# A change to a kernel

A Trainium2 kernel in Tile for eight cores. Each change is traced through the code before it is run; then its result is given, and at the end why.

## The inputs

From the reference program:

~~~python
kernel_name = 'mk_conv_preact_d1_conv_nhwc256_de0d3d'
~~~

The reference program's inputs, by name, type and shape, before any split over the cores:

~~~text
x: bfloat16 [4, 64, 64, 256]
L0_conv_coarse: bfloat16 [4, 32, 32, 256]
L0_conv_attend_w: bfloat16 [256, 256]
L0_conv_select_w: bfloat16 [256, 256]
L0_conv_offset_w: bfloat16 [512, 512]
L0_conv_om_w: bfloat16 [3, 3, 512, 216]
L0_conv_om_b: bfloat16 [216]
L0_conv_dcn_w: bfloat16 [3, 3, 256, 256]
L0_conv_dcn_b: bfloat16 [256]
~~~

## The kernel

This version passes the check below. Parts that the changes do not touch are left out, as marked.

~~~python
from contextlib import ExitStack
import ml_dtypes
import numpy as np
import concourse.bass as bass
import concourse.tile as tile
from concourse import mybir
from concourse.libnrt import (
    PhysicalAddress,
    get_dma_mask_from_physical,
    logical_to_physical_core_id,
)
BF = mybir.dt.bfloat16
F32 = mybir.dt.float32
U16 = mybir.dt.uint16
ALU = mybir.AluOpType
ACTF = mybir.ActivationFunctionType
PSUM = bass.MemoryType.PSUM
SP = mybir.EngineType.SP
POOL = mybir.EngineType.Pool
H = W = 64
C = 256
NG, NK = 8, 9
GK = NG * NK
HALF_ROWS = 32
TROWS, TCOLS = 50, 42
REACH = 8
WROWS = 24
WIN = WROWS * TCOLS
IDX_MAX = 22 * TCOLS + 40
FCOLS = 66
FMAX = 64 * FCOLS + 64
MAGIC = 12582912.0
NBLK = 8
OMS = 216 // 8
UPC = 6 * 64 + 6 * 32
def input_shard_spec():
    b = ("core_a", "core_b")
    return {
        "x": (b, None, None, None),
        "L0_conv_coarse": (b, None, None, None),
        "L0_conv_om_w": (None, None, None, ("core_a", "core_b", "hbm")),
    }
def _consts():
    bf = ml_dtypes.bfloat16
    p = np.arange(128)
    eye = np.eye(128, dtype=np.float32)
    perm = (p[:, None] == ((p % 8) * 16 + p // 8)[None, :]).astype(np.float32)
    mats = np.concatenate([eye, -TCOLS * perm, -perm, -eye], axis=1).astype(bf)
    hx = np.zeros((32, 64), np.float32)
    for u in range(64):
        i = u // 2
        o = i - 1 if u % 2 == 0 else i + 1
        hx[i, u] += 0.75
        hx[min(max(o, 0), 31), u] += 0.25
    def up_matrix(shift, lo, hi, first):
        m = np.zeros((4, 32, 6, 64), np.float32)
        n = np.zeros((4, 32, 6, 32), np.float32)
        for j in range(6):
# ... lines 59 to 61 left out
            i = u // 2
            o = i - 1 if u % 2 == 0 else i + 1
            if lo == 0:
                o = min(max(o, 0), 31)
            for row, wt in ((i, 0.75), (o, 0.25)):
                m[row - first, :, j, :] += wt * hx
# ... lines 68 to 74 left out
    ups[1, 1] = up_matrix(32 + 27, 0, 64, 28)
    ups = np.concatenate([np.stack([mid, mid])[:, None], ups], axis=1)
    ups = ups.transpose(0, 2, 1, 3).reshape(2, 128, 3 * UPC).astype(bf)
    tab = np.zeros((2, 128, 20), np.float32)
    for h in range(2):
# ... lines 80 to 86 left out
        for blk in range(8):
            rb, s = blk // 2, blk % 2
            start = 32 * h + 8 * rb + ky - REACH
            colbase = -1 if s == 0 else 23
            tab[h, :, 12 + blk] = IDX_MAX - ((63 - start) * TCOLS + 63 - colbase)
    grp = (p[:, None] // 8 == p[None, :] // 8).astype(np.float32) / (8.0 * H * W)
    kc = np.zeros((1, 216), np.float32)
    for ch in range(144):
        k = (ch // 2) % 9
        kc[0, ch] = (k // 3 - 1) if ch % 2 == 0 else (k % 3 - 1)
    hup = np.zeros((4, 32, 3, 2, 4, 32), np.float32)
    for kx in range(3):
# ... lines 99 to 113 left out
def kernel(tc, ins, outs):
    nc = tc.nc
    V, A, P, T, S = nc.vector, nc.scalar, nc.gpsimd, nc.tensor, nc.sync
# ... lines 117 to 128 left out
    recv = nc.dram_tensor("recv", [4, H, W, C], BF, kind="Internal")
    recv_far = nc.dram_tensor("recv_far", [4, H, W, C], BF, kind="Internal")
    iscr = [nc.dram_tensor(f"iscr{b}", [GK, 16, 32], U16, kind="Internal") for b in range(NBLK)]
    spid = S.partition_id()
    h = S.snap(spid % 2)
    with ExitStack() as top:
        const = top.enter_context(tc.tile_pool(name="const", bufs=1))
        wk = top.enter_context(tc.tile_pool(name="wk", bufs=1))
        wp3 = top.enter_context(tc.tile_pool(name="wp3", bufs=1))
        psp = top.enter_context(tc.tile_pool(name="psp", bufs=1, space=PSUM))
        mats = const.tile([128, 512], BF, name="mats")
        ident, mrow, mcol, nident = [mats[:, 128 * i : 128 * i + 128] for i in range(4)]
        tab = const.tile([128, 20], F32, name="tab")
        brow = const.tile([128, 216], BF, name="brow")
        ones = const.tile([128, 128], BF, name="ones")
        dcnb = const.tile([128, 2], BF, name="dcnb")
        sel = const.tile([128, 2, C], BF, name="sel")
        tabs = [
            const.tile([128, TROWS, TCOLS, 2], BF, name="tabL"),
            const.tile([128, TROWS, TCOLS, 2], BF, name="tabR"),
        ]
        Wf = const.tile([128, 2, 8, 2 * 9 * OMS], BF, name="Wf")
        Wd = const.tile([128, 9, 2, C], BF, name="Wd")
        xs = const.tile([128, 3, 2, 2, 34, 32], BF, name="xs")
        cv = const.tile([128, 2, 34, 32], BF, name="cv")
        zs = const.tile([128, 8, 8, 3, OMS], BF, name="zs")
        hup = const.tile([128, 3, 2, 128], BF, name="hup")
        fcx = const.tile([128, 16, C], BF, name="fcx")
        small = const.tile([128, 64], F32, name="small")
        bcast = const.tile([128, 4, 128], BF, name="bcast")
        reach = const.tile([128, 2 * NBLK], F32, name="reach")
        reachs = const.tile([128, 8, 1], F32, name="reachs")
        reach1 = const.tile([128, 1], F32, name="reach1")
        far = const.tile([128, 1], BF, name="far")
        farn = const.tile([128, 1], mybir.dt.int32, name="farn")
        def bank(name="ps"):
            return psp.tile([128, 512], F32, name=name, tag="ps", bufs=3)
        def dpbank():
            return psp.tile([128, 512], F32, name="z", tag="dp", bufs=2)
        def zhalf(q, half, z, eng=A):
            n = 0
            for c in range(2):
                for ky in range(3):
                    l = cv[:, c, 4 * q + ky : 4 * q + ky + 4, :].rearrange("p r c -> p (r c)")
                    w0 = (c * 9 + 3 * ky) * OMS
                    T.matmul(
                        z[:, 0 : 12 * OMS],
                        l,
                        Wf[:, 1, 4 * half : 4 * half + 4, w0 : w0 + 3 * OMS],
                        start=n == 0,
                        stop=n == 5,
                    )
                    n += 1
            (A.copy if eng is A else V.tensor_copy)(zs[:, q, 4 * half : 4 * half + 4].rearrange("p r k m -> p (r k m)"), z[:, 0 : 12 * OMS])
        def zquad(q):
            for half in range(2):
                zhalf(q, half, bank("z"))
        def conv_tile(b, t, om, mid=None):
            rb, s = b // 2, b % 2
            o = om[:, t, 0:216]
# ... lines 189 to 199 left out
        def new_om():
            return psp.tile([128, 2, 256], F32, name="om", tag="om", bufs=2)
        class Prep:
            def __init__(self, b, om, whole=None):
                self.b, self.om, self.whole = b, om, whole
            def farthest(self):
                for i in range(2):
                    past = wk.tile([128, 2, 144], BF, name="past")
                    A.activation(
                        past[:],
                        self.om[:, :, 0:144],
                        ACTF.Relu,
                        bias=small[:, 40:41],
                        scale=1.0 - 2 * i,
                        accum_out=reach[:, 2 * self.b + i : 2 * self.b + i + 1],
                    )
            def coords_u(self, t):
                b, om = self.b, self.om
                rb, s = b // 2, b % 2
                if t == 0:
                    self.u = wk.tile([128, 2, 2, GK], F32, name="u")
                uv = self.u[:].rearrange("p t y (k g) -> p t k g y", g=NG)
                q = om[:, t, 0:144].rearrange("p (g k y) -> p k g y", k=NK, y=2)
                A.activation(uv[:, t, :, :, 0], q[:, :, :, 0], ACTF.Relu, bias=tab[:, 2 * rb + t : 2 * rb + t + 1])
                A.activation(uv[:, t, :, :, 1], q[:, :, :, 1], ACTF.Relu, bias=tab[:, 8 + s : 9 + s])
            def coords_v(self):
                self.v = wk.tile([128, 2, 2, GK], F32, name="v")
                A.activation(self.v[:], self.u[:], ACTF.Relu, bias=small[:, 32:33], scale=-1.0)
                self.m = wk.tile([128, 2, GK], BF, name="m")
                A.activation(
                    self.m[:].rearrange("p t (k g) -> p t k g", g=NG),
                    self.om[:, :, 144:216].rearrange("p t (g k) -> p t k g", k=NK),
                    ACTF.Sigmoid,
                )
            def coords(self):
                self.coords_u(0)
                self.coords_u(1)
                self.coords_v()
            def round(self):
                r = self.r = wk.tile([128, 2, 2, GK], F32, name="r")
                V.tensor_scalar(r[:], self.v[:], -0.5, MAGIC, ALU.add, ALU.add)
                self.nn = wk.tile([128, 2, 2, GK], BF, name="nn")
                A.activation(self.nn[:], r[:], ACTF.Identity, bias=small[:, 33:34])
            def index(self):
                b, nn, row = self.b, self.nn, mrow
                origin, top = tab[0:GK, 12 + b : 13 + b], 35
                if self.whole is not None:
                    row, origin, top = self.whole, small[0:GK, 39:40], 37
                ip = bank("ip")
                for t in range(2):
# ... lines 250 to 252 left out
                sidx = wk.tile([GK, 16, 16], F32, name="sidx")
                A.activation(
                    sidx[:],
                    ip[0:GK, 0:256].rearrange("p (l h) -> p l h", h=16),
                    ACTF.Relu,
                    bias=origin,
                    scale=-1.0,
                )
                self.ixt = wk.tile([GK, 16, 2, 16], U16, name="ixt")
                for y in range(2):
                    A.activation(
                        self.ixt[:, :, y], sidx[:], ACTF.Relu, bias=small[0:GK, top + y : top + y + 1], scale=-1.0
                    )
            def index_store(self, q=S):
                q.dma_start(out=iscr[self.b][:], in_=self.ixt[:].rearrange("e l y i -> e l (y i)"))
            def index_direct(self, n):
                self.ix = wk.tile([128, NK, 32], U16, name="ix", bufs=2)
                for k in range(n):
                    S.dma_start(
                        out=self.ix[:, k, :], in_=self.ixt[NG * k : NG * k + NG].rearrange("g l y i -> g l (y i)")
                    )
            def index_load(self, lo=0):
                if lo == 0:
                    self.ix = wk.tile([128, NK, 32], U16, name="ix", bufs=2)
                S.dma_start(
                    out=self.ix[:, lo:], in_=iscr[self.b][NG * lo :].rearrange("(k g) l i -> (g l) k i", g=NG)
                )
            def frac(self):
                self.fr = wk.tile([128, 2, 2, GK], BF, name="fr")
                V.scalar_tensor_tensor(self.fr[:], self.r[:], -MAGIC, self.v[:], ALU.add, ALU.subtract)
            def wy0(self):
                self.wy = wk.tile([128, 2, 2, GK], BF, name="wy")
                V.tensor_tensor(self.wy[:, :, 0], self.m[:], self.fr[:, :, 0], ALU.mult)
            def wy1(self):
                V.tensor_tensor(self.wy[:, :, 1], self.m[:], self.wy[:, :, 0], ALU.add)
            def w40(self):
                self.w4 = wk.tile([128, 2, 2, 2, GK], BF, name="w4")
                fx = self.fr[:, :, 1].unsqueeze(2).broadcast_to([128, 2, 2, GK])
                V.tensor_tensor(self.w4[:, :, 0], self.wy[:], fx, ALU.mult)
            def w41(self):
                V.tensor_tensor(self.w4[:, :, 1], self.wy[:], self.w4[:, :, 0], ALU.add)
            def weights(self):
                self.frac()
                self.wy0()
                self.wy1()
                self.w40()
                self.w41()
            def weights_t(self, y):
                wp = bank("wp")
                for xx in range(2):
                    for t in range(2):
                        o = wp[0:GK].rearrange("p (n x) -> p n x", x=2)[:, 128 * t : 128 * t + 128, xx]
                        T.matmul(o, self.w4[:, t, xx, y], nident if xx != y else ident, start=True, stop=True)
                return wp
            def weights_c(self, y, wp, copy=A.copy):
                if y == 0:
                    self.wT = wk.tile([GK, 2, 512, 2], BF, name="wT", bufs=2)
                copy(self.wT[:, y], wp[0:GK].unsqueeze(2).broadcast_to([GK, 512, 2]))
            def weights_tc(self, copy=A.copy):
                self.weights_c(0, self.weights_t(0), copy)
                self.weights_c(1, self.weights_t(1))
        def load_x(b):
            for t in range(2):
                r = 8 * (b // 2) + 4 * t
                S.dma_start(
                    out=fcx[:, 2 * b + t, :],
                    in_=x[0, bass.ds(h * 32 + r, 4), 32 * (b % 2) : 32 * (b % 2) + 32, :],
                )
        preps = {}
        w3s = {}
        def new_w3(j):
            w3s[j] = wp3.tile([128, 3, 2048], BF, name="w3", bufs=3)
            return w3s[j]
        def load_w(j, taps=None):
            b, k3 = j // 3, j % 3
            if b >= NBLK:
                return
            w3 = w3s[j] if taps else new_w3(j)
            wT = preps[b].wT
            for kk in taps or range(2 if j in by_pe else 3):
                k = 3 * k3 + kk
                S.dma_start(
                    out=w3[:, kk],
                    in_=wT[NG * k : NG * k + NG]
                    .rearrange("g y n d -> g (y n d)")
                    .unsqueeze(1)
                    .broadcast_to([NG, 16, 2048]),
                )
        by_pe = (14, 15, 17, 18, 19, 20, 21, 22, 23)
        def expand(j, sel=None, kk=2, copy=A.copy):
            if sel is None and j not in by_pe:
                return
            for y in range(2):
                wp = bank("wx")
                l = bcast[0:GK, j % 3 if sel is None else sel, :]
                T.matmul(wp[:], l, preps[j // 3].wT[:, y, 0:512, 0], start=True, stop=True)
                (A.copy if y else copy)(
                    w3s[j][:, kk, 1024 * y : 1024 * y + 1024].rearrange("p (n d) -> p n d", d=2),
                    wp[:].unsqueeze(2).broadcast_to([128, 512, 2]),
                )
        with ExitStack() as st:
            sp = st.enter_context(tc.tile_pool(name="start", bufs=1))
            attw = sp.tile([128, 2, C], BF, name="attw")
            offx = sp.tile([128, 2, 512], BF, name="offx")
            offc = sp.tile([128, 2, 512], BF, name="offc")
            omw = sp.tile([128, 9, 4 * OMS], BF, name="omw")
            wmine = sp.tile([128, 2, 2 * 9 * OMS], BF, name="wmine")
            selT = sp.tile([128, 2, C], BF, name="selT")
            grp = sp.tile([128, 128], F32, name="grp")
            mfb = sp.tile([128, 2], BF, name="mfb")
            part = sp.tile([128, 4], F32, name="part")
            parts = sp.tile([128, 8, 4], F32, name="parts")
            picked = sp.tile([128, 4, 8], F32, name="picked")
            pair = sp.tile([128, 8], F32, name="pair")
            xo = sp.tile([128, 16, 258], BF, name="xo")
            xh = sp.tile([128, C], BF, name="xh")
            sp.tile([128, 2480], BF, name="pad")
            xT = sp.tile([128, 2, 34, W], BF, name="xT")
            dg = sp.tile([128, 2, 128], F32, name="dg")
            AT = sp.tile([128, 4, 512], BF, name="AT")
            sp.tile([128, 2304], BF, name="pad2")
            cg = sp.tile([128, 3, C], BF, name="cg")
            ups = sp.tile([128, 2, UPC], BF, name="ups")
            cgs = {g: cg[:, g, :] for g in range(3)}
            upm = {v: ups[:, v] for v in range(2)}
            manual = tc.manual_schedule(
                engines={mybir.EngineType.PE, mybir.EngineType.DVE, SP, mybir.EngineType.Activation, POOL}
            )
            st.enter_context(manual)
            V.memset(ones[:], 1.0)
            V.memset(brow[:], 0.0)
            V.memset(small[:, 32:33], 65.0)
            V.memset(small[:, 33:34], -MAGIC)
            V.memset(small[:, 40:41], 1.0 - REACH)
            V.memset(small[:, 22:24], -0.5)
            V.memset(small[:, 35:36], float(IDX_MAX))
            V.memset(small[:, 36:37], float(IDX_MAX + TCOLS))
            V.memset(xo[:, :, 0:1], 1.0)
            V.memset(xo[:, :, 257:258], 1.0)
            P.memset(xs[:, 0, :, 0, :, 0:1], 0.0)
            P.memset(xs[:, 2, :, 1, :, 31:32], 0.0)
            P.memset(tabs[0][:, :, 0, :], 0.0)
            P.memset(tabs[1][:, :, 41, :], 0.0)
            offw = ins["L0_conv_offset_w"]
            first_row = [(11, 0), (14, 0), (16, 1), (16, 4), (16, 7), (16, 10), (15, 13), (12, 16), (9, 19)]
            def load_coarse(g):
                mul, off = first_row[g]
                S.dma_start(
                    out=cgs[g],
                    in_=coarse[0, bass.ds(h * mul + off, 4), :, :].rearrange("r w c -> (r w) c"),
                )
            def load_ups(v):
                S.dma_start(
                    out=upm[v],
                    in_=ups_d[bass.ds(h, 1), :, v * UPC : v * UPC + UPC].rearrange("o p n -> (o p) n"),
                )
# ... lines 409 to 415 left out
            for j in range(2):
                S.dma_start(out=xo[:, 8 * j : 8 * j + 8, 1:257], in_=xown[:, 8 * j : 8 * j + 8, :])
            A.activation(small[:, 34:35], small[:, 32:33], ACTF.Sigmoid)
            load_coarse(1)
            load_ups(1)
# ... lines 421 to 436 left out
            for m in range(4):
                ps = bank()
                for f in range(2):
                    T.matmul(ps[:, 0:256], offx[:, f, m:512:4], selT[:, f, :], start=f == 0, stop=f == 1)
                (A.copy if m % 2 else V.tensor_copy)(AT[:, m, 0:256], ps[:, 0:256])
            with tc.collective(replica_groups=group, shared_outs=[Wf[:], parts[:]], sems=3) as wcc:
                for half in range(2):
                    if half == 1:
                        for m in range(4):
                            ps = bank()
# ... lines 447 to 450 left out
                            if m % 2:
                                A.mul(AT[:, m, 256:512], ps[:, 0:256], 2.0)
                            else:
                                V.tensor_scalar(AT[:, m, 256:512], ps[:, 0:256], 2.0, None, ALU.mult)
                    for c in range(2):
                        kt = 2 * half + c
                        ps = bank()
                        for m in range(4):
# ... lines 459 to 464 left out
                            )
                        (A.copy if c else V.tensor_copy)(
                            wmine[:, half, c * 9 * OMS : (c + 1) * 9 * OMS], ps[:, 0 : 9 * OMS]
                        )
                    wcc.remote_dma_broadcast_einops(
                        Wf[:, half], wmine[:, half], remote_sem=wcc.sems[half], repeat="R p f -> S p R f"
                    )
                def table_mm(g, tags=("ps", "ps")):
                    v = {1: 1, 6: 2}.get(g, 0)
                    nr = 6 if g < 8 else 2
                    msk = tab[:, 10:11] if g == 0 else tab[:, 11:12] if g >= 7 else None
                    res = []
                    for c in range(2):
                        ps = psp.tile([128, 512], F32, name="ps", tag=tags[c], bufs={"ps": 3, "dp": 2, "f": 1}[tags[c]])
                        T.matmul(ps[:, 0 : nr * 64], cgs[g][:, c:C:2], upm[v][:, 0 : nr * 64], start=True, stop=True)
                        res.append((6 * g, nr, c, ps[:, 0 : nr * 64].rearrange("p (r w) -> p r w", w=W), msk))
                    return res
                def columns(s, res, eng):
                    for r0, nr, c, psv, msk in res:
                        o = tabs[s][:, r0 : r0 + nr, 1 - s : 42 - s, c]
                        i = psv[:, :, 23 * s : 23 * s + 41]
                        if msk is not None:
                            (eng.mul if eng is A else eng.tensor_scalar_mul)(o, i, msk)
                        else:
                            (eng.copy if eng is A else eng.tensor_copy)(o, i)
                def table(g, eng):
                    res = table_mm(g)
                    columns(0, res, A)
                    columns(1, res, eng)
                def vertical(g, ps=None):
                    v = {1: 1, 6: 2}.get(g, 0)
                    r0 = 6 * g - 8
                    lo = max(-r0, 0)
                    ps = ps or bank()
                    for c in range(2):
                        T.matmul(ps[:, 192 * c : 192 * c + 192], cgs[g][:, c:C:2], upm[v][:, 384:UPC], start=True, stop=True)
                    A.copy(
                        cv[:, :, r0 + lo : r0 + 6, :],
                        ps[:, 0:384].rearrange("p (t r w) -> p t r w", t=2, w=32)[:, :, lo:6, :],
                    )
                gram = [psp.tile([128, 512], F32, name=f"gram{c}", tag="dp", bufs=2) for c in range(2)]
                def stats(t, i, first, last):
                    T.matmul(gram[0][:, 0:129], t[:, i, 1:129], t[:, i, 0:129], start=first, stop=last)
                    T.matmul(gram[1][:, 0:129], t[:, i, 129:257], t[:, i, 129:258], start=first, stop=last)
# ... lines 509 to 515 left out
                for i2 in range(8):
# ... lines 517 to 528 left out
                    for c in range(2):
                        (A.copy if c else V.tensor_copy)(
                            xT[:, c, 4 * i2 + 1 : 4 * i2 + 5, :],
                            ps[:, c * 256 : c * 256 + 256].rearrange("p (r w) -> p r w", w=W),
# ... lines 533 to 537 left out
                for c in range(2):
                    V.tensor_reduce(part[:, 2 + c : 3 + c], dg[:, c], axis=mybir.AxisListType.X, op=ALU.add)
                wcc.remote_dma_broadcast_einops(parts[:], part[:], remote_sem=wcc.sems[2], repeat="R p f -> S p R f")
                vertical(1)
                vertical(2)
                dg2 = sp.tile([128, 2, 128], F32, name="dg")
# ... lines 544 to 552 left out
            S.dma_start(out=bcast[:], in_=bc_d[:, :, :])
            for half in (1, 0):
                wcc.wait_inc(wcc.sems[half], 16, acquire=[Wf[:, half]])
            wcc.wait_inc(wcc.sems[2], 16, acquire=[parts[:]])
            table(0, V)
# ... lines 558 to 567 left out
            )
            V.tensor_reduce(small[:, 0:4], picked[:], axis=mybir.AxisListType.X, op=ALU.add)
            pst = psp.tile([128, 2, C], F32, name="pst", tag="f", bufs=1).rearrange("p t c -> p (t c)")
            T.matmul(pst[:, 0:4], grp[:], small[:, 0:4], start=True, stop=True)
            mg, ex2 = small[:, 4:6], small[:, 6:8]
            zhalf(0, 1, zb[1])
            zhalf(1, 0, zb[2])
            V.tensor_copy(small[:, 4:8], pst[:, 0:4])
            var, rstd, mf, sg = small[:, 8:10], small[:, 10:12], small[:, 12:14], small[:, 14:16]
            sc, nb = small[:, 16:18], small[:, 18:20]
            V.tensor_tensor(var, mg, mg, ALU.mult)
            V.tensor_tensor(var, ex2, var, ALU.subtract)
            V.tensor_scalar(var, var, 1e-5, None, ALU.add)
            P.tensor_tensor(rstd, var, small[:, 22:24], ALU.pow)
            V.scalar_tensor_tensor(mf, small[:, 0:2], 1.0 / (H * W), mg, ALU.mult, ALU.subtract)
            V.tensor_tensor(mfb[:], mf, rstd, ALU.mult)
            for o in range(2):
                for c in range(2):
                    T.matmul(pst[:, 4 + o : 5 + o], attw[:, c, o * 128 : o * 128 + 128], mfb[:, c : c + 1], start=c == 0, stop=c == 1)
            A.activation(sg, pst[:, 4:6], ACTF.Sigmoid)
            zhalf(1, 1, zb[3])
            om0, om1 = new_om(), new_om()
            p0, p1 = preps[0], preps[1] = Prep(0, om0), Prep(1, om1)
            V.scalar_tensor_tensor(sc, sg, 1.0, rstd, ALU.add, ALU.mult)
            V.scalar_tensor_tensor(nb, mg, -1.0, sc, ALU.mult, ALU.mult)
            def normalized(s, c, lo, hi, eng):
                for kx in (1, 0, 2):
                    a = 32 * s + kx - 1
                    a0, a1 = max(a, 0), min(a + 32, 64)
                    o = xs[:, kx, c, s, lo:hi, a0 - a : a1 - a]
                    i = xT[:, c, lo:hi, a0:a1]
                    if eng is A:
                        A.activation(o, i, ACTF.Identity, bias=nb[:, c : c + 1], scale=sc[:, c : c + 1])
                    else:
                        eng.tensor_scalar(o, i, sc[:, c : c + 1], nb[:, c : c + 1], ALU.mult, ALU.add)
                if lo == 0 or hi == 34:
                    row, msk = (0, 10) if lo == 0 else (33, 11)
                    hv = xs[:, :, c, s, row, :]
                    if eng is A:
                        A.mul(hv, hv, tab[:, msk : msk + 1])
                    else:
                        eng.tensor_scalar(hv, hv, tab[:, msk : msk + 1], None, ALU.mult)
            normalized(0, 0, 0, 6, V)
            normalized(0, 1, 0, 6, A)
# ... lines 612 to 622 left out
            t2 = table_mm(2)
            t3 = table_mm(3, ("dp", "dp"))
            columns(1, t2, V)
            p0.coords()
# ... lines 627 to 634 left out
            p0.weights_tc(V.tensor_copy)
            new_w3(0)
            load_w(0, (1, 2))
            expand(0, 3, 0, V.tensor_copy)
            p0.index_load(3)
            load_w(1)
            for g in (3, 4):
                vertical(g, dpbank())
# ... lines 643 to 645 left out
            conv_tile(1, 1, om1)
            V.tensor_copy(small[:, 24:26], dcnb[:])
            p1.coords()
            columns(1, t4, A)
            load_w(2)
        with ExitStack() as st:
            gp = st.enter_context(tc.tile_pool(name="gp", bufs=1, reuse_waits="tile"))
            depth = 3
            def gather(b, k3, whole=None):
                rb, s = b // 2, b % 2
                g3 = gp.tile([128, 3, 2048], BF, name="g3", bufs=depth)
                for kk in range(3):
                    k = 3 * k3 + kk
                    if whole is None:
                        r0 = (8 * rb + k // 3) * TCOLS
                        words = tabs[s][:].rearrange("p r c e -> p (r c e)").bitcast(F32)[:, r0 : r0 + WIN]
                    else:
                        words = whole[:].rearrange("p r c e -> p (r c e)").bitcast(F32)
                    P.indirect_copy(
                        g3[:, kk].bitcast(F32).rearrange("p (n e) -> p n e", e=2),
                        words.rearrange("p (n e) -> p n e", e=2),
                        preps[b].ix[:, k, :],
                        True,
                    )
                return g3
            def blend(g3, w3, mode, then=(), tapwise=False, pool=False):
                then = dict(then)
                s3 = gp.tile([128, 3, 1024], BF, name="s3", bufs=depth)
                def rows(lo, hi, o, eng=V):
                    eng.tensor_tensor(o[:, lo:hi, 0:1024], g3[:, lo:hi, 0:1024], g3[:, lo:hi, 1024:2048], ALU.add)
                for kk in range(3):
                    V.tensor_tensor(g3[:, kk], g3[:, kk], w3[:, kk], ALU.mult)
                    if tapwise:
                        rows(kk, kk + 1, s3)
                    if kk in then:
                        then[kk]()
                if not tapwise:
                    if pool:
                        rows(2, 3, s3, P)
                    rows(0, 2 if mode == 3 or pool else 3, g3 if mode == 2 else s3)
                if 3 in then:
                    then[3]()
                if mode == 2:
                    gv = g3[:, :, 0:1024].rearrange("p k (n x e) -> p k n x e", x=2, e=2)
                    o = s3[:, :, 0:512].rearrange("p k (n e) -> p k n e", e=2)
                    V.tensor_tensor(o, gv[:, :, :, 0], gv[:, :, :, 1], ALU.add)
                n = {1: 2, 2: 1, 3: 2}[mode]
                src = [(s3[:, kk], n) for kk in range(3)]
                if mode == 3:
                    src[2] = (g3[:, 2], 4)
                return src
            def dcn(dp, src, k3):
                for kk in range(3):
                    tap(dp, src[kk], 3 * k3 + kk)
            def tap(dp, src, k, ts=(0, 1)):
                if isinstance(dp, list):
                    for t in ts:
                        pixels(dp[t], src, k, 128 * t, 128 * t + 128)
                else:
                    pixels(dp, src, k, 0, 256)
            def pixels(dp, src, k, lo, hi):
                s, n = src
                px = s[:, 0 : 512 * n].rearrange("p (y n x e) -> p y n x e", y=max(n // 2, 1), n=256, e=2)
                for e in range(2):
                    for half in range(2):
                        for i in range(n):
                            T.matmul(
                                dp[:, half, 0 : hi - lo],
                                Wd[:, k, e, half * 128 : half * 128 + 128],
                                px[:, i // 2, lo:hi, i % 2, e],
                                start=(k + e + half + i == 0),
                                stop=(k == 8 and e == 1 and half == 1 and i == n - 1),
                            )
            def relu(dp, n=C, split=0):
                rr = [wk.tile([128, C], BF, name=f"rr{half}", bufs=2) for half in range(2)]
                for half in range(2):
                    bias = small[:, 24 + half : 25 + half]
                    if split:
                        V.tensor_scalar(rr[half][:, 0:n], dp[:, half, 0:n], bias, 0.0, ALU.add, ALU.max)
                    else:
                        A.activation(rr[half][:, 0:n], dp[:, half, 0:n], ACTF.Relu, bias=bias)
                return rr
            def base(b, f, ts=(0, 1)):
                rb, s = b // 2, b % 2
                for i, t in enumerate(ts):
                    r = 8 * rb + 4 * t + 1
                    for c in range(2):
                        l = xs[:, 1, c, s, r : r + 4, :].rearrange("p r c -> p (r c)")
                        T.matmul(f[:, i], l, sel[:, c, :], start=i + c == 0, stop=False)
                    T.matmul(f[:, i], ident, fcx[:, 2 * b + t, :], start=False, stop=False)
                return f
            def finish(b, f, rr, ts=(0, 1)):
                n = len(ts)
                for i in range(n):
                    for half in range(2):
                        T.matmul(
                            f[:, i, half * 128 : half * 128 + 128],
                            rr[half][:, 128 * i : 128 * i + 128],
                            ident,
                            start=False,
                            stop=i + half == n,
                        )
                A.copy(fcx[:, 2 * b + ts[0] : 2 * b + ts[0] + n], f[:, 0:n])
            def rect(dram, bi, h0, b, ts):
                r, s = 32 * h0 + 8 * (b // 2) + 4 * ts[0], b % 2
                return dram[bi, r : r + 4 * len(ts), 32 * s : 32 * s + 32, :].rearrange(
                    "(t r) w c -> r w t c", t=len(ts)
                )
            def rows_of(dram, b, ts):
                r, s = 8 * (b // 2) + 4 * ts[0], b % 2
                return dram[:].rearrange("b (h r) w c -> (b h) r w c", h=2)[
                    1:8, r : r + 4 * len(ts), 32 * s : 32 * s + 32, :
                ]
            def copy_out(blocks):
                for arm in tc.SwitchCoreId([POOL], n=128):
                    if arm.logical % 8 == 0:
                        for b in blocks:
                            P.dma_start(out=rows_of(out, b, (0, 1)), in_=rows_of(recv, b, (0, 1)))
            def send(cc, j, blocks, late=(), recv=recv, ts=(0, 1)):
                for arm in tc.SwitchCoreId([POOL], n=128):
                    me = arm.logical % 8
                    root = arm.logical - me
                    if me == 0:
                        if j == 0:
                            cc.wait_entry_barrier(synchronizes=[recv[:]])
                        total = sum(
                            bin(get_dma_mask_from_physical(logical_to_physical_core_id(root + q), arm.pa.phys)).count("1")
                            for q in range(1, 8)
                        )
                        if blocks:
                            cc.wait_inc(cc.sems[j], total * len(blocks), acquire=[rows_of(recv, b, ts) for b in blocks])
                        for b in late:
                            P.dma_start(out=rows_of(out, b, ts), in_=rows_of(recv, b, ts))
                        continue
                    phys = logical_to_physical_core_id(root)
                    pa = PhysicalAddress.from_phys(phys)
                    mask = get_dma_mask_from_physical(arm.pa.phys, phys)
                    for b in blocks:
                        cc.remote_dma(
                            rect(recv, me // 2, me % 2, b, ts),
                            fcx[:, 2 * b + ts[0] : 2 * b + ts[-1] + 1, :],
                            remote_sem=cc.sems[j],
                            pid=pa.pnc,
                            routing_id=pa.rid,
                            dma_engine_mask=mask,
                        )
                for b in blocks:
                    for t in ts:
                        r = 8 * (b // 2) + 4 * t
                        S.dma_start(out=out[0, r : r + 4, 32 * (b % 2) : 32 * (b % 2) + 32, :], in_=fcx[:, 2 * b + t, :])
# ... lines 796 to 798 left out
            with tc.collective(replica_groups=group, shared_outs=[recv[:], reachs[:]], sems=10) as cc:
                with tc.manual_schedule(engines=engines):
                    last = None
                    load_x(0)
                    nsent = 0
                    ahead = {}
                    def gathered(b, k3):
                        for j in range(3 * b + k3, min(3 * b + k3 + 3, 3 * NBLK)):
                            if j not in ahead:
                                ahead[j] = gather(j // 3, j % 3)
                        return ahead[3 * b + k3]
                    for b in range(NBLK):
                        dp = psp.tile([128, 2, C], F32, name="dp", tag="dp", bufs=2)
                        if b == NBLK - 1:
                            dp = [dp, psp.tile([128, 2, C], F32, name="dp", tag="dp", bufs=2)]
                        nxt = None
                        prv = preps.get(b + 1)
                        mode = {0: (1, 2, 1), 1: (1, 2, 2), 2: (1, 2, 2), 3: (1, 2, 1), 6: (1, 3, 1)}.get(b, (1, 1, 1))
                        g3 = gathered(b, 0)
                        if b == 0:
                            prv = None
                            s3 = blend(g3, w3s[0], 1, {1: p1.round, 2: p1.weights}, True)
                            om = new_om()
# ... lines 822 to 830 left out
                        def mid():
                            if last:
                                finish(*last)
                            if prv:
                                wps.append(prv.weights_t(0))
                            if b == 0:
                                p1.weights_tc()
                        if b + 2 < NBLK:
                            conv_tile(b + 2, 1, om, mid)
                            nxt = preps[b + 2] = Prep(b + 2, om)
                            nxt.coords()
                        else:
                            mid()
                        if prv:
# ... lines 845 to 850 left out
                        if b == 0:
                            rest = gp.tile([128, 3, 1024], BF, name="s3", bufs=3).rearrange("p a b -> p (a b)")
# ... lines 853 to 855 left out
                            for n, v in enumerate((0, 2)):
                                upm[v] = rest[:, 1024 + n * UPC : 1024 + n * UPC + UPC]
                                load_ups(v)
                        dcn(dp, s3, 0)
                        if b == NBLK - 1:
                            expand(3 * b + 2)
                            fs = [psp.tile([128, 2, C], F32, name="f", tag="f", bufs=1), new_om()]
# ... lines 863 to 869 left out
                        g3 = gathered(b, 1)
                        s3 = blend(g3, w3s[3 * b + 1], mode[1], {3: nxt.round} if nxt and b else {}, b == NBLK - 1)
                        if b == 0:
                            nxt.round()
                        if prv:
                            prv.weights_c(1, wps[1])
                        load_w(3 * b + 3)
                        if b + 4 < 8:
                            zquad(b + 4)
                        if b == 0:
                            dcn(dp, s3, 1)
                        if nxt:
                            nxt.index()
                            nxt.index_store()
                        load_w(3 * b + 4)
                        if nxt:
                            nxt.index_load()
                        if b:
                            dcn(dp, s3, 1)
                        if b == 0:
                            p1.farthest()
                        if nxt:
                            nxt.farthest()
                        if b < 3:
                            table(5 + b, A)
                        if b < 2:
                            vertical(5 + b)
                        if b == 2:
                            table(8, A)
                        expand(3 * b + 3)
                        if b + 3 < NBLK:
                            om = new_om()
                            conv_tile(b + 3, 0, om)
                        if b < NBLK - 1:
                            f = base(b, psp.tile([128, 2, C], F32, name="f", tag="f", bufs=1))
                        g3 = gathered(b, 2)
                        if b == 6:
                            V.tensor_reduce(reach1[:], reach[:], axis=mybir.AxisListType.X, op=ALU.max)
                            cc.remote_dma_broadcast_einops(
                                reachs[:], reach1[:], remote_sem=cc.sems[9], repeat="R p f -> S p R f"
                            )
                        if b == NBLK - 1:
                            break
                        prep = {0: nxt.frac, 1: nxt.wy0, 2: nxt.wy1, 3: nxt.w40} if nxt else {}
                        s3 = blend(g3, w3s[3 * b + 2], mode[2], prep)
                        load_w(3 * b + 5)
                        dcn(dp, s3, 2)
                        last = (b, f, relu(dp))
                        expand(3 * b + 4)
                        if b < NBLK - 2:
                            expand(3 * b + 5)
                    w3 = w3s[23]
                    s3 = gp.tile([128, 3, 1024], BF, name="s3", bufs=depth)
                    for kk in range(2):
                        V.tensor_tensor(g3[:, kk], g3[:, kk], w3[:, kk], ALU.mult)
                        V.tensor_tensor(s3[:, kk], g3[:, kk, 0:1024], g3[:, kk, 1024:2048], ALU.add)
                        tap(dp, (s3[:, kk], 2), 6 + kk)
                    for t in range(2):
                        gv = g3[:, 2].rearrange("p (y n) -> p y n", y=2)[:, :, 512 * t : 512 * t + 512]
                        wv = w3[:, 2].rearrange("p (y n) -> p y n", y=2)[:, :, 512 * t : 512 * t + 512]
                        V.tensor_tensor(gv, gv, wv, ALU.mult)
                        V.tensor_tensor(s3[:, 2, 512 * t : 512 * t + 512], gv[:, 0], gv[:, 1], ALU.add)
                    for t in range(2):
                        tap(dp, (s3[:, 2], 2), 8, (t,))
                    for t in range(2):
                        finish(b, fs[t], relu(dp[t], 128, t), (t,))
                        send(cc, nsent + t, [b], [b], ts=(t,))
                    cc.wait_inc(cc.sems[9], 16, acquire=[reachs[:]])
                    V.tensor_reduce(reach1[:], reachs[:].rearrange("p r o -> p (r o)"), axis=mybir.AxisListType.X, op=ALU.max)
                    V.tensor_scalar(far[:], reach1[:], 0.0, None, ALU.is_gt)
                    ps = bank()
                    T.matmul(ps[:, 0:1], ones[:], far[:], start=True, stop=True)
                    A.copy(farn[:], ps[:, 0:1])
        with ExitStack() as st:
            gp = st.enter_context(tc.tile_pool(name="far", bufs=1))
            depth = 1
            anyfar = nc.values_load(farn[0:1, 0:1], min_val=0, max_val=128)
            with tc.If(anyfar > 0):
                rowf = gp.tile([128, 128], BF, name="rowf")
                tabw = gp.tile([128, FCOLS, FCOLS, 2], BF, name="tabw")
                cgw = gp.tile([128, 12, C], BF, name="cgw")
                upw = gp.tile([128, 3, 384], BF, name="upw")
                V.tensor_scalar(rowf[:], mrow, FCOLS / TCOLS, None, ALU.mult)
                V.memset(small[:, 39:40], 0.0)
                V.memset(small[:, 37:38], float(FMAX))
                V.memset(small[:, 38:39], float(FMAX + FCOLS))
                V.memset(tabw[:, :, 0:66:65, :], 0.0)
                for v, hh in ((0, 0), (1, 0), (2, 1)):
                    S.dma_start(out=upw[:, v], in_=ups_d[hh, :, v * UPC : v * UPC + 384])
                firsts = [0] + list(range(1, 29, 3)) + [28]
                for g, f0 in enumerate(firsts):
                    S.dma_start(out=cgw[:, g], in_=coarse[0, f0 : f0 + 4, :, :].rearrange("r w c -> (r w) c"))
                    v = {0: 1, 11: 2}.get(g, 0)
                    j0, j1, r0 = {0: (2, 6, 0), 11: (4, 6, 64)}.get(g, (0, 6, 2 * f0 + 2))
                    for c in range(2):
                        ps = bank()
                        T.matmul(ps[:, 0:384], cgw[:, g, c:C:2], upw[:, v], start=True, stop=True)
                        V.tensor_copy(
                            tabw[:, r0 : r0 + j1 - j0, 1:65, c],
                            ps[:, 64 * j0 : 64 * j1].rearrange("p (r w) -> p r w", w=W),
                        )
                for b in range(NBLK):
                    om = new_om()
                    conv_tile(b, 0, om)
                    conv_tile(b, 1, om)
                    p = preps[b] = Prep(b, om, rowf[:])
                    p.coords()
                    p.round()
                    p.index()
                    p.index_store()
                    p.index_load()
                    p.weights()
                    p.weights_tc()
                    load_x(b)
                    f = base(b, psp.tile([128, 2, C], F32, name="f", tag="f", bufs=1))
                    dp = psp.tile([128, 2, C], F32, name="dp", tag="dp", bufs=2)
                    for k3 in range(3):
                        load_w(3 * b + k3)
                        dcn(dp, blend(gather(b, k3, tabw), w3s[3 * b + k3], 1), k3)
                    finish(b, f, relu(dp))
                with tc.collective(replica_groups=group, shared_outs=[recv_far[:]], sems=1) as cc:
                    send(cc, 0, list(range(NBLK)), list(range(NBLK)), recv_far)
~~~

## The check

Each version is built for the chip and then run in the instruction-level simulator with its race detector on. The run must end, and the outputs must be finite and agree with the reference within bounds. A version can fail by a data race, a semaphore race, a deadlock, NaN or inf, wrong values, a read of memory that it has not written, or a refusal by the build. The simulator fills memory that was never written with NaN and refuses most reads of bytes that still belong to an earlier tile. Tile gives a tile its slot at its first write; tiles of one tag take their slots in the order in which the code first writes them, while other ready work may be reordered; a deadlock over slots is found when the kernel is built.

## Change 1, to the kernel above

~~~diff
--- before.py
+++ after.py
@@ -936,7 +936,7 @@
                         send(cc, nsent + t, [b], [b], ts=(t,))
                     cc.wait_inc(cc.sems[9], 16, acquire=[reachs[:]])
                     V.tensor_reduce(reach1[:], reachs[:].rearrange("p r o -> p (r o)"), axis=mybir.AxisListType.X, op=ALU.max)
-                    V.tensor_scalar(far[:], reach1[:], 0.0, None, ALU.is_gt)
+                    V.tensor_scalar(far[:], reach1[:], 0.0, None, ALU.is_ge)
                     ps = bank()
                     T.matmul(ps[:, 0:1], ones[:], far[:], start=True, stop=True)
                     A.copy(farn[:], ps[:, 0:1])
~~~

### Trace

1. The diff has one hunk. `V.tensor_scalar(far[:], reach1[:], 0.0, None, ALU.is_gt)` becomes `ALU.is_ge`. It touches `far` ([128,1] bf16), and through it one "ps" bank, `farn`, and the register `anyfar` that guards `tc.If(anyfar > 0)`. Shapes, tags, slots and semaphores are unchanged.

2. Operand legality: `far` and `reach1` are SBUF [128,1], and the instruction keeps the same form on VectorE with another compare. It still writes 0 or 1 in bf16, both exact. This closes.

3. What is in `reach1`? `farthest` runs `A.activation(past[:], ..., ACTF.Relu, bias=small[:, 40:41], scale=1.0 - 2 * i, accum_out=reach[...])`, with `small[:,40]` = 1 - 8 = -7. Each `reach` column sums relu(±offset - 7), so it is at least 0. The max over 16 columns, then over the 8 cores' `reachs`, is also at least 0.

4. Old compare: with no offset past 7 in size, `reach1` is 0 and `far` is 0. New compare: 0 >= 0 is true, so `far` is 1 on all 128 partitions for any finite input. The matmul with `ones` gives 128, `farn` = 128, within `max_val=128`. Every core therefore enters the If body, and all agree, so the collective inside has all its members.

5. Is the If body merely a slower route to the same answer? It recomputes all 8 blocks from a whole 66 by 66 table. Rows of `tabw`: g=0 writes rows 0 to 3; f0=1,4,...,28 write 4 to 63 in sixes; g=11 writes 64 and 65. Columns 1 to 64 come from the copies, 0 and 65 from `tabw[:, :, 0:66:65, :]`. The whole table is written.

6. State left by the main part: `zs` quads 4 to 7 come from `zquad(b + 4)` for b=0..3, the earlier ones from earlier code (some lines left out). `load_x(b)` refills `fcx`, overwritten by the earlier `finish`. `small` columns 37 to 39 and `rowf` are written before `index` uses them. Nothing is missing here in printed lines; `conv_tile` and the middle of `index` are left out.

7. Weights in the far loop: `load_w(3 * b + k3)` followed by `blend(gather(b, k3, tabw), w3s[3 * b + k3], 1)`. First trip, b=0: j=0,1,2 are not in `by_pe`, so `range(2 if j in by_pe else 3)` is 3 and all of `w3[:, 0:3]` is loaded. The same holds through j=13.

8. Middle trip, b=4, k3=2: j=14, and `by_pe = (14, 15, 17, 18, 19, 20, 21, 22, 23)`. Is tap 2 loaded? `load_w(14)` calls `new_w3(14)` and stores kk=0 and 1 only. In the main part, `expand` fills kk=2 for those j. The far loop, printed without gaps, never calls `expand`, nor is `by_pe` reassigned in any printed line.

9. The reader: `blend` runs `V.tensor_tensor(g3[:, kk], g3[:, kk], w3[:, kk], ALU.mult)` for kk=0,1,2. At kk=2 it reads 2048 bf16 elements that the new tile never had written. Tag "w3" has 3 slots; 24 main tiles precede, so far j=14 takes the slot of far j=11, whose `load_w` filled tap 2. Those bytes still belong to the j=11 tile, and the simulator refuses such a read. If it let it through, block 4 would use block 3's weights for tap 8.

10. Last trip, b=7: j=21,22,23 are all in `by_pe`, so the gap recurs in each. The first bad one is j=14.

11. Can the send fail earlier? `send(cc, 0, ..., recv_far)` comes after all eight blocks, hence after the bad read on each core. Its entry wait names `synchronizes=[recv[:]]`, the main part's global, while `recv` is the parameter `recv_far`; the parameter shadows it, so this closes.

12. Weighing: the If is taken on every schedule, and tap 2 of j=14 is then read without a write in that tile. A refused read comes first; stale values reaching the output would be the alternative. The forecast is a read of another tile's data.

Verdict before the run: it reads memory that it has not written, or goes out of bounds (chance of passing: 12 in 100).

### Result

The version read memory that it had not written, or went out of bounds.

~~~text
concourse.bass_interp.WorkerFailure: Worker process crashed during simulation: 1 (exit code 1), 2 (exit code 1), 3 (exit code 1), 4 (exit code 1), 5 (exit code 1), 6 (exit code 1), 7 (exit code 1), 8 (exit code 1)
Worker 1 raised RuntimeError: Attempt to read data for sbuf tensor w3_5092 (id: 365) accessed memory that's potentially conflicting with
- w3_4870 (line 324, id: 342)
(The other workers' errors are in this exception's `raised`, and on stderr.)
~~~

## Trying a fix

Steps 8 and 9 found it: `w3_5092` is the far loop's j=14 tile, read at tap 2, where the bytes still belong to `w3_4870`, the j=11 tile. The far loop must fill tap 2 for every j in `by_pe`; `expand` already does that.

~~~diff
--- before.py
+++ after.py
@@ -986,4 +986,5 @@
                     for k3 in range(3):
                         load_w(3 * b + k3)
+                        expand(3 * b + k3)
                         dcn(dp, blend(gather(b, k3, tabw), w3s[3 * b + k3], 1), k3)
                     finish(b, f, relu(dp))
~~~

`expand` returns at once for j outside `by_pe`; for 14, 15 and 17 to 23 it writes all 2048 elements of tap 2 from the far block's own `wT`, before `blend` reads them. Each call takes two more "ps" banks in turn, each copied out at once, so the 3 slots suffice. The remaining risk is a fault hidden in blocks 4 to 7 or in the `recv_far` send, which the refused read kept from finishing. A pass is more likely than not. Chance of passing: 77 in 100.

The patched version passed the check.

The run confirms that with tap 2 filled the far loop, which `is_ge` makes every core run, ends with outputs within bounds; no chip ran it. This cures the fault and keeps the compare, adding two matmuls and two copies out of PSUM for each of the nine `by_pe` tiles. The cause's "the j=11 tile" is a likely reading: the message names no j. The printed code shows no other place with the gap: the main loop calls `expand` itself for each `by_pe` tile. The matrix in `bcast` comes from `bc_d`, whose making is left out; that it picks the weights of tap 2 rests on the pass.

## Why change 1 failed

The deciding rule, from the check's description, is that the simulator refuses most reads of bytes that still belong to an earlier tile. Before the change `is_gt` protected these lines: with nothing past the reach the far loop did not run. On a chip the branch would use block 3's tap 8 weights for block 4: harm by the code, not run.

The trace in hindsight. The forecast was right. Step 8 decided it, finding tap 2 of j=14 unfilled, and step 9 held on the slot: recounted, far j=14 and j=11 are tiles 38 and 35 from zero, both slot 2 of 3.

Step 11 has a false phrase: `synchronizes=[recv[:]]` is not "the main part's global"; inside `send` it is the parameter, here `recv_far`, as that step's own end says.

The reading in step 3 of "±offset" rests partly on `conv_tile`, which is left out; the sign of `reach` does not. The original passing kernel kept the same gap behind `is_gt`; the patched version closes it.

To carry over. When a change makes a guarded fallback run, trace its shared helpers for work that the main path completes elsewhere, such as a tap that `load_w` skips because `expand` fills it.
